# A change to a kernel

A Trainium2 kernel in raw Bass. Each change is traced through the code before it is run; then its result is given, and at the end why.

## The inputs

From the reference program:

~~~python
kernel_name = 'mk_sandwich_d2_jaxref_r8_e8e8c6'
~~~

The reference program's inputs, by name, type and shape:

~~~text
L0_attn_x: float32 [4, 512, 256]
L0_attn_W_in: float32 [1156, 256]
L0_attn_conv_w: float32 [640, 4]
L0_attn_conv_b: float32 [640]
L0_attn_A_log: float32 [4]
L0_attn_dt_bias: float32 [4]
L0_attn_D: float32 [4]
L0_attn_W_out: float32 [256, 512]
L0_ffn_W1: float32 [1024, 256]
L0_ffn_W2: float32 [256, 1024]
L0_ffn_W3: float32 [1024, 256]
L1_attn_memory: float32 [256, 128]
L1_attn_Wq: float32 [1024, 256]
L1_attn_Wk: float32 [1024, 128]
L1_attn_Wv: float32 [1024, 128]
L1_attn_Wo: float32 [256, 1024]
L1_attn_log_beta: float32 [8]
L1_attn_g_state: float32 [256]
L1_attn_b_state: float32 [256]
L1_attn_g_mem: float32 [128]
L1_attn_b_mem: float32 [128]
L1_ffn_ln1_w: float32 [256]
L1_ffn_ln2_w: float32 [256]
L1_ffn_kv_d_w: float32 [256, 64]
L1_ffn_q_d_w: float32 [256, 64]
L1_ffn_k_u_w: float32 [64, 128]
L1_ffn_v_u_w: float32 [64, 256]
L1_ffn_q_u_w: float32 [64, 128]
L1_ffn_rope_k_w: float32 [256, 128]
L1_ffn_rope_q_w: float32 [64, 128]
L1_ffn_o_w: float32 [256, 256]
L1_ffn_sh_gate: float32 [256, 128]
L1_ffn_sh_up: float32 [256, 128]
L1_ffn_sh_down: float32 [128, 256]
L1_ffn_r_gate: float32 [7, 256, 128]
L1_ffn_r_up: float32 [7, 256, 128]
L1_ffn_r_down: float32 [7, 128, 256]
L1_ffn_router_w: float32 [256, 7]
L1_ffn_router_b: float32 [7]
~~~

## The kernel

This version passes the check below. Parts that the changes do not touch are left out, as marked.

~~~python
from contextlib import ExitStack
import itertools
import numpy as np
import concourse.bass as bass
from concourse import mybir
F32 = mybir.dt.float32
BF16 = mybir.dt.bfloat16
ALU = mybir.AluOpType
ACT = mybir.ActivationFunctionType
AX = mybir.AxisListType
P = 128
B, S, D = 4, 512, 256
TPB = S // P
TILES = B * TPB
KD = D // P
DI, DS, NH0 = 512, 64, 4
DCONV = 4
CJ = NH0 + 2
WIN = 2 * DI + 2 * DS + NH0
HID = 1024
HT = HID // P
NHM, NMEM, MD = 8, 256, 128
KN = NMEM // P
STEPS = 3
NHA, HDA, LAT = 16, 16, 64
NG = 4
# ... lines 27 to 30 left out
VEC = {}
# ... lines 32 to 37 left out
NVEC = _at
def at(i, per, n):
    return i * per + n
def norm_stats(dve, src, stats, mv):
    dve.bn_stats(stats, src)
    dve.drain()
    return dve.bn_aggr(mv, stats)
def load_block(nc, T):
    with nc.Block() as block:
        @block.gpsimd
        def _(pool):
            pool.memset(T["half_neg"][:], -0.5)
            pool.memset(T["eps"][:], EPS)
            pool.memset(T["eps_ssm"][:], EPS_SSM)
# ... lines 52 to 59 left out
def layer0_block(nc, T, dram):
    X, ident, tri, vec, w_in, w_out = (T[n] for n in ("X", "ident", "tri", "vec", "w_in", "w_out"))
    w1, w3, had, fly = (T[n] for n in ("w1", "w3", "had", "fly"))
    w2h = T["w2"]
    col = lambda name: vec[:, VEC[name][0]:VEC[name][1]]
    sems = []
    with ExitStack() as ctx:
        def sb(name, shape, dt=F32):
            return ctx.enter_context(nc.sbuf_tensor(name, shape, dt))
        def sem(name):
            sems.append(nc.alloc_semaphore(name=name))
# ... lines 71 to 85 stand in the diff
        expn = sb("m_expn", [P, TPB * NH0])
        den = sb("m_den", [P, TPB * NH0])
        zz = sb("m_zz", [P, TPB * NH0])
        zsq = sb("m_zsq", [P, TPB * NH0])
# ... lines 90 to 97 stand in the diff
        cs_k = sb("m_cs_k", [P, NH0])
        seg = sb("m_seg", [P, NH0, P])
        left = sb("m_left", [P, NH0])
# ... lines 101 to 111 stand in the diff
        ysq = sb("m_ysq", [P, DI])
        ms = sb("m_ms", [P, 1])
        ms_eps = sb("m_ms_eps", [P, 1])
        rms = sb("m_rms", [P, 1])
        yz = sb("m_yz", [P, DI])
        yzT = sb("m_yzT", [P, DI // P, P])
        ostats = sb("m_ostats", [P, 6])
        omv = sb("m_omv", [P, 2])
# ... lines 120 to 139 stand in the diff
            "proj_done", "conv_in_ready", "conv_ready", "silu_ready"))
        dt_done, z_done, z_ready = sem("m_dt_done"), sem("m_z_done"), sem("m_z_ready")
        a_ready, nabs_ready, expn_ready, dA_ready = (sem("m_" + n) for n in (
            "a_ready", "nabs_ready", "expn_ready", "dA_ready"))
        xt_in_psum, xt_ready, bc_in_psum, cb_ready, cs_done, seg_ready, exp_ready = (sem("m_" + n) for n in (
            "xt_in_psum", "xt_ready", "bc_in_psum", "cb_ready", "cs_done", "seg_ready", "exp_ready"))
        xd_ready, xds_ready, W_ready, y_done, st_done, state_ready, yv_ready = (sem("m_" + n) for n in (
            "xd_ready", "xds_ready", "W_ready", "y_done", "st_done", "state_ready", "yv_ready"))
        ms_ready, rms_ready, yz_ready, yzT_in_psum, yzT_ready, o_done, omv_ready, ors_ready, x_ready = (
            sem("m_" + n) for n in ("ms_ready", "rms_ready", "yz_ready", "yzT_in_psum", "yzT_ready", "o_done",
                                    "omv_ready", "ors_ready", "x_ready"))
        fly_ready, had_done, w2h_ready = sem("f_fly_ready"), sem("f_had_done"), sem("f_w2h_ready")
        f_mv_ready, f_rstd_ready, f_xn_ready = sem("f_mv_ready"), sem("f_rstd_ready"), sem("f_xn_ready")
        f_xnT_in_psum, f_xnT_ready = sem("f_xnT_in_psum"), sem("f_xnT_ready")
        gate_done, up_done, gate_ready, hidden_ready = (sem("f_" + n) for n in (
            "gate_done", "up_done", "gate_ready", "hidden_ready"))
        f_o_done, f_omv_ready, f_ors_ready, f_x_ready = (sem("f_" + n) for n in (
            "o_done", "omv_ready", "ors_ready", "x_ready"))
        block = ctx.enter_context(nc.Block())
        def tap(j, k):
            n = P if j < NH0 else DS
            return vec[0:n, VEC["conv_w"][0] + j * DCONV + k:VEC["conv_w"][0] + j * DCONV + k + 1]
        def heads(ap):
            return ap.unsqueeze(2).to_broadcast([ap.shape[0], NH0, P])
        def z_bank(t):
# ... lines 165 to 176 stand in the diff
            for name in LOAD_SMALL:
                sp.dma_start(T[name][:], dram[name]).then_inc(T["s_small"], 16)
            for name in LOAD_SSM:
                sp.dma_start(T[name][:], dram[name]).then_inc(T["s_ssm"], 16)
            sp.dma_start(X[:, TPB:, :], dram["x"][:, TPB:, :]).then_inc(T["s_xs"], 16)
            for name in LOAD_FFN:
                sp.dma_start(T[name][:], dram[name]).then_inc(T["s_ffn"], 16)
            for name in LOAD_MEM:
                sp.dma_start(T[name], dram[name]).then_inc(T["s_mem"], 16)
        @block.vector
        def _(dve):
# ... lines 188 to 204 left out
            def f_row_stats(f):
                dve.wait_ge(x_ready, at(f, TPB, TPB))
                for t in range(TPB):
                    dve.bn_stats(f_stats[:, t, :], X[:, f * TPB + t, :])
                dve.drain()
                for t in range(TPB):
                    last = dve.bn_aggr(f_mv[:, t, :], f_stats[:, t, :])
                last.then_inc(f_mv_ready, 1)
            def f_normed_rows(f):
                dve.wait_ge(f_rstd_ready, f + 1)
                dve.wait_ge(xnT_in_psum, min(f + 2, B))
                for t in range(TPB):
                    last = dve.tensor_scalar(xn[:, t, :], X[:, f * TPB + t, :], f_mv[:, t, 0:1], f_rstd[:, t:t + 1],
                                             ALU.subtract, ALU.mult)
                last.then_inc(f_xn_ready, 1)
# ... lines 220 to 227 left out
            def steps(b):
# ... lines 229 to 251 left out
                dve.tensor_copy(dA_rep[:], dA[:].unsqueeze(2).to_broadcast([P, TPB * NH0, P])).then_inc(dA_ready, 1)
            def convolve(b, *js):
                for j in js:
                    n = P if j < NH0 else DS
                    dve.wait_ge(conv_in_ready, at(b, CJ, j + 1))
# ... lines 257 to 262 left out
            def hide(f, *js):
                for j in js:
                    if f < 0:
                        continue
                    if f == 0 and j == 0:
# ... lines 268 to 285 stand in the diff
            def chunk_sums(b, t):
# ... lines 287 to 329 left out
            def cycle(b):
# ... lines 331 to 374 left out
                f_out(f, 2)
                chunk_out(b, 2)
                f_stats_out(f, 3)
# ... lines 378 to 384 stand in the diff
            dve.wait_ge(a_ready, 1)
# ... lines 386 to 396 stand in the diff
            four = lambda ap: ap.rearrange("p (h q) -> p h q", h=NH0)
            def row_rstd(b):
                pool.wait_ge(mv_ready, b + 1)
                pool.tensor_tensor(var_eps[:], mv[:, :, 1], T["eps"][:, 0:TPB], ALU.add)
                pool.drain()
                pool.tensor_tensor(rstd[:], var_eps[:], T["half_neg"][:, 0:TPB], ALU.pow).then_inc(rstd_ready, 1)
            def f_row_rstd(f):
                pool.wait_ge(f_mv_ready, f + 1)
                pool.tensor_tensor(f_var_eps[:], f_mv[:, :, 1], T["eps"][:, 0:TPB], ALU.add)
                pool.drain()
                pool.tensor_tensor(f_rstd[:], f_var_eps[:], T["half_neg"][:, 0:TPB], ALU.pow).then_inc(f_rstd_ready, 1)
# ... lines 408 to 426 left out
                pool.tensor_tensor(rms[:], ms_eps[:], T["half_neg"][:, 0:1], ALU.pow).then_inc(rms_ready, 1)
            def out_rstd(b, t):
                pool.wait_ge(omv_ready, at(b, TPB, t + 1))
                pool.tensor_tensor(ove[:], omv[:, 1:2], T["eps"][:, 0:1], ALU.add)
                pool.drain()
                pool.tensor_tensor(ors[:], ove[:], T["half_neg"][:, 0:1], ALU.pow).then_inc(ors_ready, 1)
            def f_out_rstd(f, t):
                if f < 0:
                    return
                pool.wait_ge(f_omv_ready, at(f, TPB, t + 1))
                pool.tensor_tensor(f_ove[:, t:t + 1], f_omv[:, t, 1:2], T["eps"][:, 0:1], ALU.add)
                pool.drain()
                pool.tensor_tensor(f_ors[:, t:t + 1], f_ove[:, t:t + 1], T["half_neg"][:, 0:1],
                                   ALU.pow).then_inc(f_ors_ready, 1)
            def cycle(b):
                f, more = b - 1, b + 1 < B
# ... lines 443 to 454 left out
                f_out_rstd(f, 1)
                out_rstd(b, 1)
                gate_rms(b, 3)
                f_out_rstd(f, 2)
# ... lines 459 to 465 stand in the diff
            pool.wait_ge(xn_ready, 1)
            src, to, span = T["w2"], T["fly"], 1
            while span < HT:
                a = src[:].rearrange("p (g two h) d -> p g two (h d)", two=2, h=span)
                o = to[:].rearrange("p (g two h) d -> p g two (h d)", two=2, h=span)
                pool.tensor_tensor(o[:, :, 0, :], a[:, :, 0, :], a[:, :, 1, :], ALU.add)
                last = pool.tensor_tensor(o[:, :, 1, :], a[:, :, 0, :], a[:, :, 1, :], ALU.subtract)
                if 2 * span < HT:
                    pool.drain()
                src, to, span = to, src, 2 * span
# ... lines 476 to 483 stand in the diff
            act.activation(neg_a[:], col("A_log"), ACT.Exp).then_inc(a_ready, 1)
            def columns(b):
                act.wait_ge(xnT_in_psum, b + 1)
                for k in range(KD):
                    last = act.activation(xnT[:, k, :], bank[CS + k][:], ACT.Copy)
                last.then_inc(xnT_ready, 1)
            def f_columns(f):
                act.wait_ge(f_xnT_in_psum, f + 1)
                for k in range(KD):
                    last = act.activation(f_xnT[:, k, :], bank[F_GATE + k][:], ACT.Copy)
                last.then_inc(f_xnT_ready, 1)
            def steps(b):
                act.wait_ge(nabs_ready, b + 1)
                act.activation(expn[:], nabs[:], ACT.Exp).then_inc(expn_ready, 1)
            def conv_columns(b, *js):
                for j in js:
# ... lines 500 to 502 left out
                    act.activation(conv[0:n, j, :], bank[conv_bank(j)][0:n, :], ACT.Identity, scale=tap(j, DCONV - 1),
                                   bias=vec[0:n, VEC["conv_b"][0] + j:VEC["conv_b"][0] + j + 1]).then_inc(conv_in_ready, 1)
            def conv_silu(b, *js):
                for j in js:
                    n = P if j < NH0 else DS
                    act.wait_ge(conv_ready, at(b, CJ, j + 1))
                    act.activation(conv[0:n, j, :], conv[0:n, j, :], ACT.Silu).then_inc(silu_ready, 1)
            def z_silu(b, *ts):
                for t in ts:
                    act.wait_ge(z_done, at(b, TPB, t + 1))
                    act.activation(zs[:, t, :], bank[z_bank(t)][:], ACT.Silu).then_inc(z_ready, 1)
            def open_gate(f, *js):
                for j in js:
                    if f < 0:
                        continue
# ... lines 518 to 524 stand in the diff
                    act.wait_ge(xds_ready, at(b, TPB, t - 1))
                act.activation(xt[:, t % 2, :], bank[TURN][:], ACT.Copy).then_inc(xt_ready, 1)
            def chunk_decay(b, t):
# ... lines 528 to 535 left out
                act.activation(ecs[:, t % 2], bank[CS][0:DS, :].rearrange("p (h q) -> p h q", h=NH0),
                               ACT.Exp).then_inc(exp_ready, 1)
# ... lines 538 to 545 left out
            def weights(b, j):
# ... lines 547 to 549 left out
                act.activation(w2h[:, 2 * j:2 * j + 2, :], bank[j % 2][:], ACT.Copy,
                               scale=float(HID) ** -0.5).then_inc(w2h_ready, 1)
            def cycle(b):
                f, more = b - 1, b + 1 < B
# ... lines 554 to 594 left out
                if more:
                    columns(b + 1)
# ... lines 597 to 604 stand in the diff
            def columns(b):
                pe.wait_ge(xn_ready, b + 1)
                for k in range(KD):
                    for t in range(TPB):
                        last = pe.transpose(bank[CS + k][:, t * P:(t + 1) * P], xn[:, t, k * P:(k + 1) * P], ident[:])
                last.then_inc(xnT_in_psum, 1)
            def f_columns(f):
                pe.wait_ge(f_xn_ready, f + 1)
                if f:
                    pe.wait_ge(f_x_ready, at(f, TPB, 0))
                for k in range(KD):
                    for t in range(TPB):
                        last = pe.transpose(bank[F_GATE + k][:, t * P:(t + 1) * P], xn[:, t, k * P:(k + 1) * P], ident[:])
                last.then_inc(f_xnT_in_psum, 1)
# ... lines 619 to 637 left out
            def project_z(b, *ts):
                for t in ts:
                    pe.wait_ge(conv_in_ready, at(b, CJ, t + 3))
# ... lines 641 to 644 left out
            def f_pair(f, *js):
                for j in js:
                    if f < 0:
                        continue
# ... lines 649 to 668 stand in the diff
                if t == 0:
# ... lines 670 to 679 stand in the diff
                if j == 0:
                    pe.wait_ge(fly_ready, 1)
                elif j >= 2:
                    pe.wait_ge(w2h_ready, j - 1)
                pe.matmul(bank[j % 2][:], had[:], fly[:, 2 * j:2 * j + 2, :], start=True, stop=True).then_inc(had_done, 1)
            def chunk_front(b, t):
                cols = slice(t * P, (t + 1) * P)
                if t == 0:
                    pe.wait_ge(dA_ready, b + 1)
                    pe.wait_ge(silu_ready, at(b, CJ, CJ))
# ... lines 690 to 748 left out
            def cycle(b):
                f, more = b - 1, b + 1 < B
# ... lines 751 to 782 left out
                if more:
                    columns(b + 1)
                chunk_out(b, 3)
            columns(0)
# ... lines 787 to 808 stand in the diff
        rstd = sb("w_rstd", [P, KN])
        mn = sb("w_mn", [P, KN, MD])
        mnT = sb("w_mnT", [P, NMEM])
# ... lines 812 to 893 stand in the diff
FIRST_SLOT, LAST_SLOT = -3, TILES * STEPS - 1 + 9
NPAIR = NHM // 2
PASSES = 4
LANES = 4
UNITS = TILES * STEPS
TOP = 8
# ... lines 900 to 904 left out
        self.first, self.last = self.step == 0, self.step == STEPS - 1
def memory_block(nc, T):
    X, ident, vec, G1, G2, G3 = (T[n] for n in ("X", "ident", "vec", "G1", "G2", "G3"))
    col = lambda name, k: vec[:, VEC[name][0] + k:VEC[name][0] + k + 1]
    with ExitStack() as ctx:
        def sb(name, shape, dt=F32):
            return ctx.enter_context(nc.sbuf_tensor(name, shape, dt))
        def sem(name):
            return ctx.enter_context(nc.semaphore("r_" + name))
        bank = ctx.enter_context(nc.psum_tensor("r_bank", [P, 8, 512], F32))
# ... lines 915 to 917 left out
        big = NHM * NMEM
# ... lines 919 to 925 left out
        room = sb("r_room", [P, LANES, NHM, TOP])
# ... lines 927 to 938 left out
        stats = sb("r_stats", [P, LANES, 6])
        mv = sb("r_mv", [P, LANES, 2])
        var2 = sb("r_var2", [P, LANES])
        rstd = sb("r_rstd", [P, LANES])
        xn = sb("r_xn", [P, 2, D])
# ... lines 944 to 952 left out
        stats_ready, rstd_ready, xn_ready, xnT_in_psum, xnT_ready = (sem(n) for n in (
            "stats_ready", "rstd_ready", "xn_ready", "xnT_in_psum", "xnT_ready"))
# ... lines 955 to 964 left out
        out_done, ostats_ready, ors_ready, x_ready = (sem(n) for n in ("out_done", "ostats_ready", "ors_ready", "x_ready"))
# ... lines 966 to 1096 left out
                pool.tensor_tensor(rstd[:, a.lane:a.lane + 1], v, T["half_neg"][:, 0:1], ALU.pow).then_inc(rstd_ready, 1)
# ... lines 1098 to 1170 left out
                pool.tensor_tensor(ove[:], omv[:, 1:2], T["eps"][:, 0:1], ALU.add)
                pool.drain()
                pool.tensor_tensor(ors[:], ove[:], T["half_neg"][:, 0:1], ALU.pow).then_inc(ors_ready, 1)
# ... lines 1174 to 1296 left out
            def transpose(a, *pairs):
                if not a.live:
                    return
                for p in pairs:
                    if a.m * NPAIR + p >= 2:
                        pe.wait_ge(wT_ready, of_unit(a, NPAIR, p - 1))
                    for _ in range(WARM[p]):
                        pe.matmul(bank[:, TB + p % 2, 0:NMEM], ident[:], G1[:, 0, 0, :], start=True, stop=True)
                    pe.wait_ge(dve_weights, of_unit(a, len(DVE_HEADS), sum(h <= 2 * p + 1 for h in DVE_HEADS)))
                    if any(h // 2 == p for h in ACT_HEADS):
                        pe.wait_ge(act_weights, of_unit(a, len(ACT_HEADS), sum(h <= 2 * p + 1 for h in ACT_HEADS)))
                    for i in range(4):
                        h, piece = 2 * p + i // KN, i % KN
                        last = pe.transpose(bank[:, TB + p % 2, i * P:(i + 1) * P], u[a.lane][:, h, piece * P:(piece + 1) * P],
                                            ident[:])
                    last.then_inc(wT_in_psum, 1)
# ... lines 1313 to 1335 left out
def experts_block(nc, T, out):
    X, ident, vec = T["X"], T["ident"], T["vec"]
    kvq_d, k_pe, q_pe, q_rot, rk_pe, rk_rot = (T[n] for n in ("kvq_d", "k_pe", "q_pe", "q_rot", "rk_pe", "rk_rot"))
    cos_t, sin_t, v_u, o_w = (T[n] for n in ("cos_t", "sin_t", "v_u", "o_w"))
    router, before = T["router"], T["before"]
    gate, up, down = T["gate"], T["up"], T["down"]
    col = lambda name, k: vec[:, VEC[name][0] + k:VEC[name][0] + k + 1]
    HA = HDA + 1
    SLOT = 32
# ... lines 1345 to 1351 left out
    P_COLS = 10 * P
    PARTS = [("k", 0), ("q", 0), ("q", 1), ("k", 1), ("q", 2), ("q", 3)]
# ... lines 1354 to 1377 left out
    with ExitStack() as ctx:
        def sb(name, shape, dt=F32):
            return ctx.enter_context(nc.sbuf_tensor(name, shape, dt))
        def sem(name):
            return ctx.enter_context(nc.semaphore(name))
        banks = ctx.enter_context(nc.psum_tensor("e_banks", [P, 8, 512], F32))
        bank = [banks[:, i, :] for i in range(8)]
        LOOK, TURN, GATE, UP = 0, 4, 6, 7
        stats = sb("e_stats", [P, TPB, 6])
        ostats = sb("e_ostats", [P, TPB, 6])
        mv = sb("e_mv", [P, TPB, 2])
        rstd = sb("e_rstd", [P, TPB])
# ... lines 1390 to 1394 left out
        h_rows = [sb(f"e_h_rows{i}", [P, TPB, D]) for i in range(2)]
        xr = sb("e_xr", [P, TPB, D])
        xT = sb("e_xT", [P, KD, S])
        hT = sb("e_hT", [P, KD, S])
# ... lines 1399 to 1410 stand in the diff
            PT.append(turned[:, c0:c0 + 4 * (TPB - kb) * P].rearrange("p (j q) -> p j q", j=4))
        OT = sb("e_OT", [P, S])
        den = sb("e_den", [P, TPB, 4, 1])
        AO = sb("e_AO", [P, TPB, D])
        AOT = sb("e_AOT", [P, KD, S])
        act_gate = sb("e_act_gate", [P, 2, S])
        squares = act_gate[:].rearrange("p a (t d) -> p (a t) d", d=D)
        hidden = AOT
# ... lines 1419 to 1440 left out
        def gate_bank(b, e):
            return GATE if b + 1 < B or e % 2 == 0 else 0
        def up_bank(b, e):
            return UP if b + 1 < B or e % 2 == 0 else 1
# ... lines 1445 to 1539 left out
            def hide(b, e):
                dve.wait_ge(R["up_done"], at(b, NEXP, e + 1))
                dve.wait_ge(R["gated"], at(b, NEXP, e + 1))
                dve.tensor_tensor(hidden[:, e % 2, :], bank[up_bank(b, e)], act_gate[:, e % 2, :],
                                  ALU.mult).then_inc(R["hidden"], 1)
# ... lines 1545 to 1782 left out
            def open_gate(b, e):
                act.wait_ge(R["gate_done"], at(b, NEXP, e + 1))
                if e >= 2:
                    act.wait_ge(R["hidden"], at(b, NEXP, e - 1))
                act.activation(act_gate[:, e % 2, :], bank[gate_bank(b, e)], ACT.Tanh, scale=0.5).then_inc(R["act_gate"], 1)
# ... lines 1788 to 2086 left out
LOAD_SSM = ("w_in", "w_out")
LOAD_FFN = ("w1", "w3", "w2", "had")
LOAD_MEM = ("memory", "wq", "wk", "wv", "wo")
# ... lines 2090 to 2092 left out
def program(nc, dram, shapes, out, upto=4):
    T = {}
    def place(ctx, names):
        for name in names:
            T[name] = ctx.enter_context(nc.sbuf_tensor(name, list(shapes[name]), F32))
    with ExitStack() as keep:
        for name in ("s_x", "s_xs", "s_small", "s_ssm", "s_ffn", "s_mem", "s_moe", "s_exp", "s_out"):
            T[name] = keep.enter_context(nc.semaphore(name))
        T["X"] = keep.enter_context(nc.sbuf_tensor("X", [P, TILES, D], F32))
        for name in ("half_neg", "eps", "eps_ssm"):
            T[name] = keep.enter_context(nc.sbuf_tensor(name, [P, 2 * NHM], F32))
        place(keep, LOAD_SMALL)
        widths = [int(np.prod(shapes[name][1:])) for name in LOAD_MEM]
        T["mem_arena"] = keep.enter_context(nc.sbuf_tensor("mem_arena", [P, sum(widths)], F32))
# ... lines 2107 to 2128 stand in the diff
            @block.sync
            def _(sp):
                if upto < 4:
                    for b in range(B):
                        sp.dma_start(out.rearrange("b (t p) d -> p b t d", p=P)[:, b],
                                     T["X"][:, b * TPB:(b + 1) * TPB, :]).then_inc(T["s_out"], 16)
                sp.wait_ge(T["s_out"], 16 * B)
                sp.wait_ge(T["s_mem"], 16 * len(LOAD_MEM))
# ... lines 2137 to 2140 left out
def shape_constants():
    f = np.float32
    ident = np.eye(P, dtype=f)
# ... lines 2144 to 2159 left out
    before = np.zeros((P, NR, NEXP), f)
# ... lines 2161 to 2166 left out
def lay_out(i):
# ... lines 2168 to 2171 left out
    vec = np.zeros((P, NVEC), np.float32)
# ... lines 2173 to 2200 left out
    def pack(w, first, swap=False, paired=False):
# ... lines 2202 to 2249 left out
~~~

## The check

Each version is built for the chip and then run in the instruction-level simulator with its race detector on. The run must end, and the outputs must be finite and agree with the reference within bounds. A version can fail by a data race, a semaphore race, a deadlock, NaN or inf, wrong values, a read of memory that it has not written, or a refusal by the build. The simulator fills memory that was never written with NaN and refuses most reads of bytes that still belong to an earlier tile. The race detector takes semaphore waits and drains, with what follows from them, as order. Queue order serves between TensorE's matmuls and transposes, except in the row-tile case below; on another engine it does not order a compute instruction's write after an earlier compute instruction's read, whatever the distance. It also counts as data races, when nothing orders them, two engines on one PSUM bank and 32-partition quadrant, reads included; two matmuls from different row tiles of one tiling mode into one bank and quadrant; and two Pool instructions in which different Q7 cores both read or both write the same 16 partitions, the cores being counted from each operand's start partition. A wait on an engine's compute instruction covers its earlier compute instructions. Most reads of SBUF or PSUM bytes last written under another tensor's name are refused, padding included.

## Change 1, to the kernel above

~~~diff
--- before.py
+++ after.py
@@ -71,15 +71,23 @@
             return sems[-1]
         bank = [ctx.enter_context(nc.psum_tensor(f"m_bank{i}", [P, 512], F32)) for i in range(8)]
         F_GATE, F_UP, CS, BC, TURN, Y, ST, O = range(8)
+        room = T["arena"]
+        conv = room[:, 0:CJ * S].rearrange("p (j s) -> p j s", j=CJ)
+        at0 = CJ * S
+        zs = room[:, at0:at0 + TPB * DI].rearrange("p (t d) -> p t d", t=TPB)
+        at0 += TPB * DI
+        dA_rep = room[:, at0:at0 + TPB * NH0 * P].rearrange("p (r q) -> p r q", q=P)
+        at0 += TPB * NH0 * P
+        xt, xd, xds, skip, W = (room[:, at0 + i * 2 * DI:at0 + (i + 1) * 2 * DI].rearrange("p (t d) -> p t d", t=2)
+                                for i in range(5))
+        W = W.rearrange("p t (h q) -> p t h q", h=NH0)
         stats = sb("m_stats", [P, TPB, 6])
         mv = sb("m_mv", [P, TPB, 2])
         var_eps = sb("m_var_eps", [P, TPB])
         rstd = sb("m_rstd", [P, TPB])
-        xn = sb("m_xn", [P, TPB, D])
+        xn = T["m_xn"]
         xnT = sb("m_xnT", [P, KD, S])
         conv_in = sb("m_conv_in", [P, CJ, S + DCONV - 1])
-        conv = sb("m_conv", [P, CJ, S])
-        zs = sb("m_zs", [P, TPB, DI])
         neg_a = sb("m_neg_a", [P, NH0])
         dt_raw = sb("m_dt_raw", [P, TPB, NH0])
         nabs = sb("m_nabs", [P, TPB * NH0])
@@ -90,8 +98,6 @@
         poly = sb("m_poly", [P, TPB * NH0])
         dt = sb("m_dt", [P, TPB, NH0])
         dA = sb("m_dA", [P, TPB * NH0])
-        dA_rep = sb("m_dA_rep", [P, TPB * NH0, P])
-        xt = sb("m_xt", [P, 2, DI])
         Bt = sb("m_Bt", [P, 2, DS])
         CBm = sb("m_CBm", [P, P])
         diag = sb("m_diag", [P, NH0, P])
@@ -101,11 +107,7 @@
         decay = sb("m_decay", [P, NH0, P])
         el = sb("m_el", [P, NH0])
         ecs = sb("m_ecs", [DS, 2, NH0, P])
-        W = sb("m_W", [P, 2, NH0, P])
-        xd = sb("m_xd", [P, 2, DI])
         dst = sb("m_dst", [P, NH0])
-        xds = sb("m_xds", [P, 2, DI])
-        skip = sb("m_skip", [P, 2, DI])
         Ce = sb("m_Ce", [DS, 2, NH0, P])
         state = sb("m_state", [DS, DI])
         yv = sb("m_yv", [P, DI])
@@ -120,20 +122,20 @@
         ove = sb("m_ove", [P, 1])
         ors = sb("m_ors", [P, 1])
         onorm = sb("m_onorm", [P, D])
-        f_stats = sb("f_stats", [P, TPB, 6])
-        f_mv = sb("f_mv", [P, TPB, 2])
-        f_var_eps = sb("f_var_eps", [P, TPB])
-        f_rstd = sb("f_rstd", [P, TPB])
-        f_xnT = sb("f_xnT", [P, KD, S])
-        act_gate = sb("f_act_gate", [P, 2, S])
-        half = sb("f_hidden", [P, HT // 2, S])
+        f_stats = T["f_stats"]
+        f_mv = T["f_mv"]
+        f_var_eps = T["f_var_eps"]
+        f_rstd = T["f_rstd"]
+        f_xnT = T["f_xnT"]
+        act_gate = T["f_act_gate"]
+        half = T["f_hidden"]
         fly_s = fly[:].rearrange("p (j two) d -> p j (two d)", two=2)
         hidden = [fly_s[:, j, :] if j < HT // 2 else half[:, j - HT // 2, :] for j in range(HT)]
-        f_ostats = sb("f_ostats", [P, 6])
-        f_omv = sb("f_omv", [P, TPB, 2])
-        f_ove = sb("f_ove", [P, TPB])
-        f_ors = sb("f_ors", [P, TPB])
-        f_onorm = sb("f_onorm", [P, D])
+        f_ostats = T["f_ostats"]
+        f_omv = T["f_omv"]
+        f_ove = T["f_ove"]
+        f_ors = T["f_ors"]
+        f_onorm = T["f_onorm"]
         mv_ready, rstd_ready, xn_ready = sem("m_mv_ready"), sem("m_rstd_ready"), sem("m_xn_ready")
         xnT_in_psum, xnT_ready = sem("m_xnT_in_psum"), sem("m_xnT_ready")
         proj_done, conv_in_ready, conv_ready, silu_ready = (sem("m_" + n) for n in (
@@ -165,12 +167,6 @@
             return (CS, BC, Y, ST)[t]
         def conv_bank(j):
             return (Y, ST, CS, BC, Y, ST)[j]
-        def gate_bank(f, j):
-            return F_GATE if f + 1 < B or j % 2 == 0 else 2
-        def up_bank(f, j):
-            return F_UP if f + 1 < B or j % 2 == 0 else 3
-        def out_bank(f, t):
-            return t % 2 if f + 1 < B else 4 + t
         @block.sync
         def _(sp):
             sp.dma_start(X[:, 0:TPB, :], dram["x"][:, 0:TPB, :]).then_inc(T["s_x"], 16)
@@ -268,18 +264,18 @@
                         dve.wait_ge(had_done, HT // 2)
                     dve.wait_ge(up_done, at(f, HT, j + 1))
                     dve.wait_ge(gate_ready, at(f, HT, j + 1))
-                    dve.tensor_tensor(hidden[j], bank[up_bank(f, j)][:], act_gate[:, j % 2, :],
+                    dve.tensor_tensor(hidden[j], bank[F_UP][:], act_gate[:, j % 2, :],
                                       ALU.mult).then_inc(hidden_ready, 1)
             def f_stats_out(f, t):
                 if f < 0:
                     return
                 dve.wait_ge(f_o_done, at(f, TPB, t + 1))
-                norm_stats(dve, bank[out_bank(f, t)][:, 0:D], f_ostats[:], f_omv[:, t, :]).then_inc(f_omv_ready, 1)
+                norm_stats(dve, bank[t % 2][:, 0:D], f_ostats[:], f_omv[:, t, :]).then_inc(f_omv_ready, 1)
             def f_out(f, t):
                 if f < 0:
                     return
                 dve.wait_ge(f_ors_ready, at(f, TPB, t + 1))
-                dve.tensor_scalar(f_onorm[:], bank[out_bank(f, t)][:, 0:D], f_omv[:, t, 0:1], f_ors[:, t:t + 1],
+                dve.tensor_scalar(f_onorm[:], bank[t % 2][:, 0:D], f_omv[:, t, 0:1], f_ors[:, t:t + 1],
                                   ALU.subtract, ALU.mult)
                 dve.drain()
                 dve.tensor_tensor(X[:, f * TPB + t, :], X[:, f * TPB + t, :], f_onorm[:], ALU.add).then_inc(f_x_ready, 1)
@@ -378,7 +374,8 @@
                 chunk_stats(b, 3)
                 f_out(f, 3)
                 chunk_out(b, 3)
-                f_row_stats(b)
+                if more:
+                    f_row_stats(b)
             row_stats(0)
             normed_rows(0)
             dve.wait_ge(T["s_small"], 16 * len(LOAD_SMALL))
@@ -386,11 +383,6 @@
             dve.tensor_scalar(neg_a[:], neg_a[:], -1.0, None, ALU.mult)
             for b in range(B):
                 cycle(b)
-            f_normed_rows(B - 1)
-            hide(B - 1, *range(HT))
-            for t in range(TPB):
-                f_stats_out(B - 1, t)
-                f_out(B - 1, t)
         @block.gpsimd
         def _(pool):
             skip_h = col("skip")
@@ -459,7 +451,8 @@
                 out_rstd(b, 2)
                 f_out_rstd(f, 3)
                 out_rstd(b, 3)
-                f_row_rstd(b)
+                if more:
+                    f_row_rstd(b)
             row_rstd(0)
             pool.wait_ge(T["s_small"], 16 * len(LOAD_SMALL))
             pool.wait_ge(T["s_ffn"], 16 * len(LOAD_FFN))
@@ -476,8 +469,6 @@
             last.then_inc(fly_ready, 1)
             for b in range(B):
                 cycle(b)
-            for t in range(TPB):
-                f_out_rstd(B - 1, t)
         @block.scalar
         def _(act):
             act.wait_ge(T["s_small"], 16 * len(LOAD_SMALL))
@@ -518,7 +509,7 @@
                     act.wait_ge(gate_done, at(f, HT, j + 1))
                     if j >= 2:
                         act.wait_ge(hidden_ready, at(f, HT, j - 1))
-                    act.activation(act_gate[:, j % 2, :], bank[gate_bank(f, j)][:], ACT.Silu).then_inc(gate_ready, 1)
+                    act.activation(act_gate[:, j % 2, :], bank[F_GATE][:], ACT.Silu).then_inc(gate_ready, 1)
             def chunk_rows(b, t):
                 act.wait_ge(xt_in_psum, at(b, TPB, t + 1))
                 if t >= 2:
@@ -597,8 +588,6 @@
             columns(0)
             for b in range(B):
                 cycle(b)
-            f_columns(B - 1)
-            open_gate(B - 1, *range(HT))
         @block.tensor
         def _(pe):
             pe.wait_ge(T["s_small"], 16 * len(LOAD_SMALL))
@@ -649,20 +638,16 @@
                     hs = slice(j * P, (j + 1) * P)
                     if j == 0:
                         pe.wait_ge(f_xnT_ready, f + 1)
-                    elif f + 1 < B:
+                    else:
                         pe.wait_ge(gate_ready, at(f, HT, j))
-                    elif j >= 2:
-                        pe.wait_ge(gate_ready, at(f, HT, j - 1))
                     for k in range(KD):
-                        last = pe.matmul(bank[gate_bank(f, j)][:], w1[:, k, hs], f_xnT[:, k, :], start=k == 0,
+                        last = pe.matmul(bank[F_GATE][:], w1[:, k, hs], f_xnT[:, k, :], start=k == 0,
                                          stop=k == KD - 1)
                     last.then_inc(gate_done, 1)
-                    if f + 1 < B and j:
+                    if j:
                         pe.wait_ge(hidden_ready, at(f, HT, j))
-                    elif j >= 2:
-                        pe.wait_ge(hidden_ready, at(f, HT, j - 1))
                     for k in range(KD):
-                        last = pe.matmul(bank[up_bank(f, j)][:], w3[:, k, hs], f_xnT[:, k, :], start=k == 0,
+                        last = pe.matmul(bank[F_UP][:], w3[:, k, hs], f_xnT[:, k, :], start=k == 0,
                                          stop=k == KD - 1)
                     last.then_inc(up_done, 1)
             def f_rows(f, t):
@@ -670,10 +655,10 @@
                     pe.wait_ge(hidden_ready, at(f, HT, HT))
                     if f == 0:
                         pe.wait_ge(w2h_ready, HT // 2)
-                elif t >= 2 and f + 1 < B:
+                elif t >= 2:
                     pe.wait_ge(f_x_ready, at(f, TPB, t - 1))
                 for j in range(HT):
-                    last = pe.matmul(bank[out_bank(f, t)][:, 0:D], hidden[j][:, t * P:(t + 1) * P], w2h[:, j, :],
+                    last = pe.matmul(bank[t % 2][:, 0:D], hidden[j][:, t * P:(t + 1) * P], w2h[:, j, :],
                                      start=j == 0, stop=j == HT - 1)
                 last.then_inc(f_o_done, 1)
             def weights(j):
@@ -787,22 +772,23 @@
             pe.wait_ge(T["s_ssm"], 16 * len(LOAD_SSM))
             for b in range(B):
                 cycle(b)
-            pe.wait_ge(x_ready, at(B, TPB, 0))
-            f_columns(B - 1)
-            f_pair(B - 1, *range(HT))
-            for t in range(TPB):
-                f_rows(B - 1, t)
     return sems
-def memory_weights_block(nc, T):
-    memory, wq, wk, wv, wo, ident, vec, G1, G2, G3 = (T[n] for n in (
-        "memory", "wq", "wk", "wv", "wo", "ident", "vec", "G1", "G2", "G3"))
+def join_block(nc, T):
+    X, ident, vec, w1, w3, fly, G1, G2, G3 = (T[n] for n in ("X", "ident", "vec", "w1", "w3", "fly", "G1", "G2", "G3"))
+    memory, wq, wk, wv, wo = (T[n] for n in ("memory", "wq", "wk", "wv", "wo"))
+    w2h = T["w2"]
+    xn, f_stats, f_mv, f_var_eps, f_rstd, f_xnT, act_gate, half, f_ostats, f_omv, f_ove, f_ors, f_onorm = (T[n] for n in (
+        "m_xn", "f_stats", "f_mv", "f_var_eps", "f_rstd", "f_xnT", "f_act_gate", "f_hidden", "f_ostats", "f_omv", "f_ove",
+        "f_ors", "f_onorm"))
     col = lambda name: vec[:, VEC[name][0]:VEC[name][1]]
+    first = (B - 1) * TPB
     with ExitStack() as ctx:
         def sb(name, shape, dt=F32):
             return ctx.enter_context(nc.sbuf_tensor(name, shape, dt))
         def sem(name):
             return ctx.enter_context(nc.semaphore(name))
         bank = [ctx.enter_context(nc.psum_tensor(f"w_bank{i}", [P, 512], F32)) for i in range(8)]
+        F_GATE, F_UP, KEYS, VALUES, G_AT = 0, 2, 4, 6, 4
         stats = sb("w_stats", [P, KN, 6])
         mv = sb("w_mv", [P, KN, 2])
         var_eps = sb("w_var_eps", [P, KN])
@@ -812,82 +798,224 @@
         beta = sb("w_beta", [P, NHM])
         KT = sb("w_KT", [P, NHM, NMEM])
         VT = sb("w_VT", [P, NHM, NMEM])
+        fly_s = fly[:].rearrange("p (j two) d -> p j (two d)", two=2)
+        hidden = [fly_s[:, j, :] if j < HT // 2 else half[:, j - HT // 2, :] for j in range(HT)]
         mv_ready, rstd_ready, mn_ready, mnT_in_psum, mnT_ready, beta_ready, half_beta, kv_done, kt_ready, vt_ready = (
             sem("w_" + n) for n in ("mv_ready", "rstd_ready", "mn_ready", "mnT_in_psum", "mnT_ready", "beta_ready",
                                     "half_beta", "kv_done", "kt_ready", "vt_ready"))
         g_done, act_out, dve_out = sem("w_g_done"), sem("w_act_out"), sem("w_dve_out")
+        f_mv_ready, f_rstd_ready, f_xn_ready, f_xnT_in_psum, f_xnT_ready = (
+            sem("j_" + n) for n in ("f_mv_ready", "f_rstd_ready", "f_xn_ready", "f_xnT_in_psum", "f_xnT_ready"))
+        gate_done, up_done, gate_ready, hidden_ready, o_done, omv_ready, ors_ready, x_ready = (
+            sem("j_" + n) for n in ("gate_done", "up_done", "gate_ready", "hidden_ready", "o_done", "omv_ready", "ors_ready",
+                                    "x_ready"))
         products = [(G, h) for h in range(NHM) for G in (G1, G2, G3)]
         block = ctx.enter_context(nc.Block())
+        def kv_bank(j, kind):
+            return (KEYS if kind == "k" else VALUES) + j % 2
+        def g_bank(n):
+            return G_AT + n % 4
+        def out_bank(t):
+            return t
         @block.vector
         def _(dve):
-            dve.wait_ge(T["s_mem"], 16 * len(LOAD_MEM))
-            for r in range(KN):
-                dve.bn_stats(stats[:, r, :], memory[:, r, :])
-            dve.drain()
-            for r in range(KN):
-                last = dve.bn_aggr(mv[:, r, :], stats[:, r, :])
-            last.then_inc(mv_ready, 1)
-            dve.wait_ge(rstd_ready, 1)
-            for r in range(KN):
-                last = dve.tensor_scalar(mn[:, r, :], memory[:, r, :], mv[:, r, 0:1], rstd[:, r:r + 1], ALU.subtract,
-                                         ALU.mult)
-            last.then_inc(mn_ready, 1)
-            dve.wait_ge(beta_ready, 1)
-            dve.tensor_scalar(beta[:], beta[:], 0.5, None, ALU.mult).then_inc(half_beta, 1)
-            for j in range(NHM // 2):
+            def f_row_stats():
+                for t in range(TPB):
+                    dve.bn_stats(f_stats[:, t, :], X[:, first + t, :])
+                dve.drain()
+                for t in range(TPB):
+                    last = dve.bn_aggr(f_mv[:, t, :], f_stats[:, t, :])
+                last.then_inc(f_mv_ready, 1)
+            def f_normed_rows():
+                dve.wait_ge(f_rstd_ready, 1)
+                for t in range(TPB):
+                    last = dve.tensor_scalar(xn[:, t, :], X[:, first + t, :], f_mv[:, t, 0:1], f_rstd[:, t:t + 1],
+                                             ALU.subtract, ALU.mult)
+                last.then_inc(f_xn_ready, 1)
+            def memory_stats():
+                dve.wait_ge(T["s_mem"], 16 * len(LOAD_MEM))
+                for r in range(KN):
+                    dve.bn_stats(stats[:, r, :], memory[:, r, :])
+                dve.drain()
+                for r in range(KN):
+                    last = dve.bn_aggr(mv[:, r, :], stats[:, r, :])
+                last.then_inc(mv_ready, 1)
+            def memory_rows():
+                dve.wait_ge(rstd_ready, 1)
+                for r in range(KN):
+                    last = dve.tensor_scalar(mn[:, r, :], memory[:, r, :], mv[:, r, 0:1], rstd[:, r:r + 1], ALU.subtract,
+                                             ALU.mult)
+                last.then_inc(mn_ready, 1)
+                dve.wait_ge(beta_ready, 1)
+                dve.tensor_scalar(beta[:], beta[:], 0.5, None, ALU.mult).then_inc(half_beta, 1)
+            def hide(j):
+                dve.wait_ge(up_done, j + 1)
+                dve.wait_ge(gate_ready, j + 1)
+                dve.tensor_tensor(hidden[j], bank[F_UP + j % 2][:], act_gate[:, j % 2, :], ALU.mult).then_inc(hidden_ready, 1)
+            def memory_values(j):
                 dve.wait_ge(kv_done, 2 * j + 2)
-                dve.tensor_copy(VT[:, 2 * j:2 * j + 2, :], bank[2 * j + 1][:]).then_inc(vt_ready, 1)
-            for n, (G, h) in enumerate(products):
-                if n % 2:
-                    dve.wait_ge(g_done, n + 1)
-                    dve.tensor_copy(G[:, h, :, :], bank[n % 8][:]).then_inc(dve_out, 1)
+                dve.tensor_copy(VT[:, 2 * j:2 * j + 2, :], bank[kv_bank(j, "v")][:]).then_inc(vt_ready, 1)
+            def product(n):
+                G, h = products[n]
+                dve.wait_ge(g_done, n + 1)
+                dve.tensor_copy(G[:, h, :, :], bank[g_bank(n)][:]).then_inc(dve_out, 1)
+            def f_stats_out(t):
+                dve.wait_ge(o_done, t + 1)
+                norm_stats(dve, bank[out_bank(t)][:, 0:D], f_ostats[:], f_omv[:, t, :]).then_inc(omv_ready, 1)
+            def f_out(t):
+                dve.wait_ge(ors_ready, t + 1)
+                dve.tensor_scalar(f_onorm[:], bank[out_bank(t)][:, 0:D], f_omv[:, t, 0:1], f_ors[:, t:t + 1],
+                                  ALU.subtract, ALU.mult)
+                dve.drain()
+                dve.tensor_tensor(X[:, first + t, :], X[:, first + t, :], f_onorm[:], ALU.add).then_inc(x_ready, 1)
+            f_row_stats()
+            memory_stats()
+            f_normed_rows()
+            memory_rows()
+            memory_values(0)
+            hide(0)
+            memory_values(1)
+            hide(1)
+            memory_values(2)
+            hide(2)
+            memory_values(3)
+            for j in range(3, HT):
+                hide(j)
+                product(2 * j - 5)
+            for t in range(TPB):
+                f_stats_out(t)
+                product(11 + 2 * t)
+                f_out(t)
+            for n in range(19, len(products), 2):
+                product(n)
         @block.gpsimd
         def _(pool):
+            half_neg, eps = T["half_neg"], T["eps"]
+            pool.wait_ge(f_mv_ready, 1)
+            pool.tensor_tensor(f_var_eps[:], f_mv[:, :, 1], eps[:, 0:TPB], ALU.add)
+            pool.drain()
+            pool.tensor_tensor(f_rstd[:], f_var_eps[:], half_neg[:, 0:TPB], ALU.pow).then_inc(f_rstd_ready, 1)
             pool.wait_ge(mv_ready, 1)
-            pool.tensor_tensor(var_eps[:], mv[:, :, 1], T["eps"][:, 0:KN], ALU.add)
+            pool.tensor_tensor(var_eps[:], mv[:, :, 1], eps[:, 0:KN], ALU.add)
             pool.drain()
-            pool.tensor_tensor(rstd[:], var_eps[:], T["half_neg"][:, 0:KN], ALU.pow).then_inc(rstd_ready, 1)
+            pool.tensor_tensor(rstd[:], var_eps[:], half_neg[:, 0:KN], ALU.pow).then_inc(rstd_ready, 1)
+            for t in range(TPB):
+                pool.wait_ge(omv_ready, t + 1)
+                pool.tensor_tensor(f_ove[:, t:t + 1], f_omv[:, t, 1:2], eps[:, 0:1], ALU.add)
+                pool.drain()
+                pool.tensor_tensor(f_ors[:, t:t + 1], f_ove[:, t:t + 1], half_neg[:, 0:1], ALU.pow).then_inc(ors_ready, 1)
         @block.scalar
         def _(act):
-            act.activation(beta[:], col("log_beta"), ACT.Exp).then_inc(beta_ready, 1)
-            act.wait_ge(mnT_in_psum, 1)
-            act.activation(mnT[:], bank[0][:, 0:NMEM], ACT.Identity, scale=col("g_mem"),
-                           bias=col("b_mem")).then_inc(mnT_ready, 1)
-            act.wait_ge(half_beta, 1)
-            for j in range(NHM // 2):
+            def memory_keys(j):
+                if j == 0:
+                    act.wait_ge(half_beta, 1)
                 act.wait_ge(kv_done, 2 * j + 1)
                 for i in range(2):
-                    last = act.activation(KT[:, 2 * j + i, :], bank[2 * j][:, i * NMEM:(i + 1) * NMEM], ACT.Copy,
+                    last = act.activation(KT[:, 2 * j + i, :], bank[kv_bank(j, "k")][:, i * NMEM:(i + 1) * NMEM], ACT.Copy,
                                           scale=beta[:, 2 * j + i:2 * j + i + 1])
                 last.then_inc(kt_ready, 1)
-            for n, (G, h) in enumerate(products):
-                if n % 2 == 0:
-                    act.wait_ge(g_done, n + 1)
-                    act.activation(G[:, h, :, :], bank[n % 8][:], ACT.Copy).then_inc(act_out, 1)
+            def open_gate(j):
+                act.wait_ge(gate_done, j + 1)
+                if j >= 2:
+                    act.wait_ge(hidden_ready, j - 1)
+                act.activation(act_gate[:, j % 2, :], bank[F_GATE + j % 2][:], ACT.Silu).then_inc(gate_ready, 1)
+            def product(n):
+                G, h = products[n]
+                act.wait_ge(g_done, n + 1)
+                act.activation(G[:, h, :, :], bank[g_bank(n)][:], ACT.Copy).then_inc(act_out, 1)
+            act.activation(beta[:], col("log_beta"), ACT.Exp).then_inc(beta_ready, 1)
+            act.wait_ge(f_xnT_in_psum, 1)
+            for k in range(KD):
+                last = act.activation(f_xnT[:, k, :], bank[F_GATE + k][:], ACT.Copy)
+            last.then_inc(f_xnT_ready, 1)
+            act.wait_ge(mnT_in_psum, 1)
+            act.activation(mnT[:], bank[KEYS][:, 0:NMEM], ACT.Identity, scale=col("g_mem"),
+                           bias=col("b_mem")).then_inc(mnT_ready, 1)
+            open_gate(0)
+            memory_keys(0)
+            open_gate(1)
+            memory_keys(1)
+            open_gate(2)
+            memory_keys(2)
+            open_gate(3)
+            memory_keys(3)
+            for j in range(4, HT):
+                product(2 * j - 8)
+                open_gate(j)
+            for n in range(8, len(products), 2):
+                product(n)
         @block.tensor
         def _(pe):
-            pe.wait_ge(mn_ready, 1)
-            for r in range(KN):
-                last = pe.transpose(bank[0][:, r * P:(r + 1) * P], mn[:, r, :], ident[:])
-            last.then_inc(mnT_in_psum, 1)
-            pe.wait_ge(mnT_ready, 1)
-            for j in range(NHM // 2):
-                for w, b in ((wk, 2 * j), (wv, 2 * j + 1)):
+            def pair(j):
+                hs = slice(j * P, (j + 1) * P)
+                if j >= 2:
+                    pe.wait_ge(gate_ready, j - 1)
+                for k in range(KD):
+                    last = pe.matmul(bank[F_GATE + j % 2][:], w1[:, k, hs], f_xnT[:, k, :], start=k == 0, stop=k == KD - 1)
+                last.then_inc(gate_done, 1)
+                if j >= 2:
+                    pe.wait_ge(hidden_ready, j - 1)
+                for k in range(KD):
+                    last = pe.matmul(bank[F_UP + j % 2][:], w3[:, k, hs], f_xnT[:, k, :], start=k == 0, stop=k == KD - 1)
+                last.then_inc(up_done, 1)
+            def keys_and_values(j):
+                if j >= 2:
+                    pe.wait_ge(kt_ready, j - 1)
+                    pe.wait_ge(vt_ready, j - 1)
+                for w, kind in ((wk, "k"), (wv, "v")):
                     for i in range(2):
                         h = 2 * j + i
-                        last = pe.matmul(bank[b][:, i * NMEM:(i + 1) * NMEM], w[:, h * P:(h + 1) * P], mnT[:],
+                        last = pe.matmul(bank[kv_bank(j, kind)][:, i * NMEM:(i + 1) * NMEM], w[:, h * P:(h + 1) * P], mnT[:],
                                          start=True, stop=True)
                     last.then_inc(kv_done, 1)
-            pe.wait_ge(kt_ready, NHM // 2)
-            pe.wait_ge(vt_ready, NHM // 2)
-            for n, (G, h) in enumerate(products):
-                if n >= 8:
-                    pe.wait_ge(dve_out if n % 2 else act_out, (n - 8) // 2 + 1)
+            def product(n):
+                G, h = products[n]
+                if n == 0:
+                    pe.wait_ge(kt_ready, NHM // 2)
+                    pe.wait_ge(vt_ready, NHM // 2)
+                elif n >= 4:
+                    pe.wait_ge(dve_out if n % 2 else act_out, (n - 4) // 2 + 1)
                 for piece in range(2):
                     lhs = (wq if G is G1 else VT)[:, h, piece * P:(piece + 1) * P]
                     rhs = wo[:, h, :] if G is G3 else KT[:, h, :]
-                    last = pe.matmul(bank[n % 8][:, piece * NMEM:(piece + 1) * NMEM], lhs, rhs, start=True, stop=True)
+                    last = pe.matmul(bank[g_bank(n)][:, piece * NMEM:(piece + 1) * NMEM], lhs, rhs, start=True, stop=True)
                 last.then_inc(g_done, 1)
+            def f_rows(t):
+                if t == 0:
+                    pe.wait_ge(hidden_ready, HT)
+                for j in range(HT):
+                    last = pe.matmul(bank[out_bank(t)][:, 0:D], hidden[j][:, t * P:(t + 1) * P], w2h[:, j, :],
+                                     start=j == 0, stop=j == HT - 1)
+                last.then_inc(o_done, 1)
+            pe.wait_ge(f_xn_ready, 1)
+            for k in range(KD):
+                for t in range(TPB):
+                    last = pe.transpose(bank[F_GATE + k][:, t * P:(t + 1) * P], xn[:, t, k * P:(k + 1) * P], ident[:])
+            last.then_inc(f_xnT_in_psum, 1)
+            pe.wait_ge(mn_ready, 1)
+            for r in range(KN):
+                last = pe.transpose(bank[KEYS][:, r * P:(r + 1) * P], mn[:, r, :], ident[:])
+            last.then_inc(mnT_in_psum, 1)
+            pe.wait_ge(f_xnT_ready, 1)
+            pair(0)
+            pe.wait_ge(mnT_ready, 1)
+            keys_and_values(0)
+            pair(1)
+            keys_and_values(1)
+            pair(2)
+            keys_and_values(2)
+            pair(3)
+            keys_and_values(3)
+            for j in range(4, HT):
+                pair(j)
+                product(2 * j - 8)
+                product(2 * j - 7)
+            for t in range(TPB):
+                f_rows(t)
+                product(8 + 2 * t)
+                product(9 + 2 * t)
+            for n in range(16, len(products)):
+                product(n)
 WARM = (1, 1, 1, 1)
 DVE_HEADS = (0, 1, 2, 3, 4, 5, 6, 7)
 ACT_HEADS = ()
@@ -1399,12 +1527,17 @@
         lat = sb("e_lat", [P, S])
         part_a = sb("e_part_a", [P, 2, S])
         part_b = sb("e_part_b", [P, 2, S])
-        KT = sb("e_KT", [P, NG // 2, S])
-        QT = sb("e_QT", [P, NG, S])
-        V = sb("e_V", [P, TPB, NHA, SLOT])
+        room = T["arena"]
+        rows_p = room[:, 0:4 * P_COLS].rearrange("p (j q) -> p j q", j=4)
+        at0 = 4 * P_COLS
+        KT = room[:, at0:at0 + NG // 2 * S].rearrange("p (g s) -> p g s", s=S)
+        at0 += NG // 2 * S
+        QT = room[:, at0:at0 + NG * S].rearrange("p (g s) -> p g s", s=S)
+        at0 += NG * S
+        seen = room[:, at0:at0 + 4 * S].rearrange("p (j s) -> p j s", s=S)
+        at0 += 4 * S
+        V = room[:, at0:at0 + TPB * NHA * SLOT].rearrange("p (t h c) -> p t h c", t=TPB, h=NHA)
         NM = sb("e_NM", [P, TPB, 4])
-        seen = sb("e_seen", [P, 4, S])
-        rows_p = sb("e_rows_p", [P, 4, P_COLS])
         turned = T["mem_arena"][:, 0:4 * P_COLS]
         PT = []
         for kb, c0 in enumerate((0, 16 * P, 28 * P, 36 * P)):
@@ -2107,22 +2240,27 @@
         for name, at0, width in zip(LOAD_MEM, itertools.accumulate(widths, initial=0), widths):
             view = T["mem_arena"][:, at0:at0 + width]
             T[name] = view.rearrange("p (a b) -> p a b", a=shapes[name][1]) if len(shapes[name]) == 3 else view
+        big = NHM * KN * NMEM
+        T["arena"] = keep.enter_context(nc.sbuf_tensor("arena", [P, 3 * big], F32))
         with ExitStack() as layer0:
-            place(layer0, ("w_in", "w_out") + LOAD_FFN)
+            place(layer0, LOAD_FFN)
             T["fly"] = layer0.enter_context(nc.sbuf_tensor("fly", [P, HT, D], F32))
-            load_block(nc, T)
-            if upto >= 1:
+            for name, shape in (("m_xn", (TPB, D)), ("f_stats", (TPB, 6)), ("f_mv", (TPB, 2)), ("f_var_eps", (TPB,)),
+                                ("f_rstd", (TPB,)), ("f_xnT", (KD, S)), ("f_act_gate", (2, S)),
+                                ("f_hidden", (HT // 2, S)), ("f_ostats", (6,)), ("f_omv", (TPB, 2)), ("f_ove", (TPB,)),
+                                ("f_ors", (TPB,)), ("f_onorm", (D,))):
+                T[name] = layer0.enter_context(nc.sbuf_tensor(name, [P, *shape], F32))
+            with ExitStack() as scan:
+                place(scan, LOAD_SSM)
+                load_block(nc, T)
                 done = layer0_block(nc, T, dram)
+            for i, pieces in enumerate((KD, KN, KN)):
+                T[f"G{i + 1}"] = T["arena"][:, i * big:(i + 1) * big].rearrange("p (h k n) -> p h k n", h=NHM, k=pieces)
+            join_block(nc, T)
         place(keep, LOAD_MOE + LOAD_EXP)
-        if upto >= 1:
-            nc.clear_and_free_semaphores(done)
+        nc.clear_and_free_semaphores(done)
         load_experts_block(nc, T, dram)
-        if upto >= 3:
-            with ExitStack() as memory:
-                for name, pieces in (("G1", KD), ("G2", KN), ("G3", KN)):
-                    T[name] = memory.enter_context(nc.sbuf_tensor(name, [P, NHM, pieces, NMEM], F32))
-                memory_weights_block(nc, T)
-                memory_block(nc, T)
+        memory_block(nc, T)
         if upto >= 4:
             experts_block(nc, T, out)
         with nc.Block() as block:
~~~

### Trace

1. The hunks in order, without judgement.
 - layer0_block buffers: conv, zs, dA_rep, xt, xd, xds, skip and W become views of `T["arena"]`. xn and all f_ tensors come from T.
 - layer0_block banks: gate_bank, up_bank and out_bank go, and F_GATE, F_UP and t % 2 stay.
 - The f = B-1 epilogue leaves all engines. `f_row_stats(b)` and `f_row_rstd(b)` run only if more.
 - memory_weights_block becomes join_block. It holds the last FFN quarter and the memory weights, banks 0-3 against 4-7, and 13 new j_ semaphores.
 - experts_block: rows_p, KT, QT, seen and V become arena views.
 - program: adds the arena, a nested scan stack, G1-G3 as arena views, and a later clear of `done`.

2. Do the arena views fit? The arena has 3*8*2*256 = 12288 floats. Layer 0 uses conv 3072, zs 2048, dA_rep 2048 and 5*1024 = 5120, which is 12288. Experts use 5120 + 1024 + 2048 + 2048 + 2048 = 12288. G1-G3 use 4096 each. Every layout ends exactly at the end. Each phase trades 48 KiB of own tensors for the 48 KiB arena. Join adds about 18 KiB of w_ tensors after w_in, w_out and all m_ tensors but m_xn are freed. Peak space does not grow.

3. Names: could a read meet another tensor's bytes? Views in the arena all carry the name "arena", so G, conv and V are not foreign to each other. m_xn, f_xnT, fly, w1, w3 and w2 stay allocated in the layer0 stack through join_block, so `w2h` and `hidden` keep their writers' names. Padding in V after a G phase belongs to the same name.

4. Layer 0 after the removal. In every cycle f = b-1 <= 2, so f + 1 < B always held and the old helpers gave F_GATE, F_UP and t % 2. The remaining waits are the same as the old true branches. f_mv_ready now gets increments for b = 0, 1, 2, and `f_row_rstd` waits for 1, 2, 3. Both sides are guarded by `more`, so the counts match. The removed `x_ready` wait on PE protected m_bank reuse before the epilogue; that work now sits in another Block, after the block's end.

5. Join banks, first trips. Transposes go to banks 0 and 1, ACT copies them, and `pe.wait_ge(f_xnT_ready, 1)` precedes pair(0) (gate 0, up 2) and pair(1) (gate 1, up 3). The memory transpose is in bank 4, and `mnT_ready` precedes keys_and_values(0) on banks 4 and 6. Trip 1 uses 5 and 7. Trip 2 returns to 4 and 6 after kt_ready >= 1 and vt_ready >= 1. Trip 3 waits for 2 and 2. pair(2) waits gate_ready >= 1 for bank 0 and hidden_ready >= 1 for bank 2. Each reader is done before the rewrite.

6. Product banks 4 + n % 4. n = 0 waits for kt_ready 4 and vt_ready 4, which empties banks 4 to 7. n = 4 waits act_out >= 1 (product 0), n = 5 waits dve_out >= 1 (product 1), and n = 23 waits dve_out >= 10 (product 19). n and n-4 have the same parity, so the right engine is named. ACT evacuates 0, 2, 4, 6 and then 8 to 22. DVE evacuates 1, 3, 5, 7, 9 in the j loop, 11, 13, 15, 17 in the t loop, then 19, 21, 23. None is missed or doubled, and order is ascending.

7. Out banks 0 to 3. f_rows(0) waits hidden_ready >= 8. hide(7) itself waited for gate_ready 8, so ACT's reads of banks 0 and 1 and DVE's of 2 and 3 are over. Each t has its own bank, so DVE reading bank t and PE writing bank t+1 do not collide by bank.

8. Deadlock question, start. DVE does f stats and memory stats, then waits on Pool, which serves f_rstd before rstd in the same order. ACT gives beta first, and DVE's half_beta comes before any DVE wait for kv_done. PE's pair(0) needs f_xnT; kv(0) needs mnT, which ACT produces before open_gate(0). ACT order gate 0, keys 0, gate 1, keys 1 follows PE order pair 0, kv 0, pair 1, kv 1. open_gate(2) needs hidden_ready 1, made by hide(0), which precedes memory_values(1). This part moves.

9. Middle trips. DVE j = 3: hide(3), then product(1) needs g_done 2. PE's pair(4) needs gate_ready 3 and hidden_ready 3, both before; product(0) needs vt_ready 4, from memory_values(3), before hide(3). DVE j = 5: product(5) needs PE pair(6), with hidden_ready 5 from hide(4), and product(4) with act_out 1. DVE j = 7: product(9) needs f_rows(0) with hidden_ready 8 from hide(7), just before it, and dve_out 3, product 5.

10. Last trips. t = 0: product(11) needs dve_out 4 (product 7). t = 3: product(17) needs g_done 18; PE waits dve_out 7, which is product 13, done at t = 1, and act_out 7, which is product 12. ACT's evens never wait on DVE after open_gate(7). No cycle appears.

11. Same-engine reuse on DVE. f_ostats is rewritten at t+1 after bn_aggr(t) read it: f_out(t) waited ors_ready t+1, which Pool raised after omv_ready t+1, so the read is complete. f_onorm is rewritten in f_out(t+1) after the add of f_out(t): norm_stats(t+1) has a `dve.drain()` between. X is rewritten by f_out(0) after f_normed_rows read it: f_xn_ready leads through PE and o_done back to DVE. act_gate waits hidden_ready j-1 before its slot returns. f_omv, f_ove and f_ors have a column per t.

12. Do reads see their writes? f_normed_rows reads f_mv after f_rstd_ready, whose Pool producer waited on f_mv_ready. beta goes ACT, DVE, ACT with waits on both hands. wk, wv, wq and wo reach PE through mn_ready, raised after DVE's wait for all five s_mem loads. X, w2h and fly come from the previous Block; the printed code crosses blocks this way for X and the G tensors too.

13. Semaphores: layer 0 holds 55, T has 9, join 26, about 90 against the 256 on the core, of which some are reserved. Names differ (f_ against j_ and w_). The clear of `done` comes after join, and no join wait touches those. Operands: Pool touches only SBUF, and matmul outputs stay within 512 fp32 of one bank. The two start=True halves of a bank write disjoint columns, and nothing accumulates across them.

14. Weighing: no fault was found. The riskiest new access is f_rows writing banks 0 to 3 while gate and up data were there; `pe.wait_ge(hidden_ready, HT)` closes it. The next is product n = 4 onward, closed by the parity wait. Left-out lines might use a removed helper, but nothing printed shows that. The forecast is a pass.

Verdict before the run: it passes the check (chance of passing: 88 in 100).

### Result

The version passed the check. It also gave the right result on a Trainium2 chip.

## Why change 1 passed

A near version failed with a semaphore race:

~~~text
SemaphoreRace: PE (I-3314) waits for semaphore $124 j_f_xn_ready >= 1 but is not ordered after Pool (I-3101) (cleared it to 0), which can make it false again: on hardware the wait may pass before that, after it, or never.
~~~

From that version to this one:

~~~diff
--- before.py
+++ after.py
@@ -2257,7 +2257,7 @@
             for i, pieces in enumerate((KD, KN, KN)):
                 T[f"G{i + 1}"] = T["arena"][:, i * big:(i + 1) * big].rearrange("p (h k n) -> p h k n", h=NHM, k=pieces)
-            nc.clear_and_free_semaphores(done)
             join_block(nc, T)
         place(keep, LOAD_MOE + LOAD_EXP)
+        nc.clear_and_free_semaphores(done)
         load_experts_block(nc, T, dram)
         memory_block(nc, T)
~~~

The easiest place to break was the reuse of semaphore numbers between layer 0 and `join_block`. The near version ran `nc.clear_and_free_semaphores(done)` directly before `join_block(nc, T)`. The message says that PE waits on `$124 j_f_xn_ready >= 1` and is not ordered after Pool (I-3101), which cleared that semaphore to 0. So `$124` was, likely, one of the 55 semaphores in `done`: freed, then handed to `sem("j_" + n)` while nothing ordered the clear before PE's wait. The wait could have passed on an old layer 0 count.

This version puts the clear after `join_block` and after `place(keep, LOAD_MOE + LOAD_EXP)`. While join allocates its 26 semaphores, the 55 are still held, so no join semaphore can share a number with them, and Pool has no clear in front of join's waits. The price is 9 + 55 + 26 = 90 held at once, under the 256 on the core, of which some are reserved. After the clear, `load_experts_block` still stands before `memory_block`; that it supplies the order for later reuse is likely, since its body is not printed.

The deciding rule, that a clear must be ordered with a wait on the same semaphore, comes from the check and the message. The banks hold by `pe.wait_ge(hidden_ready, HT)` and the parity wait on `dve_out` or `act_out`.

The trace in hindsight. The forecast was right. Steps 5 to 10 decided it, with counts that recompute; the 55, 9 and 26 of step 13 do too.

Step 10 is false in "ACT's evens never wait on DVE after open_gate(7)": they wait on `g_done`, and PE reaches product(10) only after product(9) has waited for `dve_out` 3. No cycle follows.

Step 13 touched the real risk but closed it thinly. "Names differ" and "no join wait touches those" do not protect: in the near version the names differed too, and a freed number was reused. What protects is that the 55 are still held during join.

Step 14 ranked the banks as riskiest. The result settles its open doubt about a removed helper in left-out lines.

To carry over. When a new block is put beside a `clear_and_free_semaphores`, check whether its semaphores can take the freed numbers and whether anything orders the clear before their first use, on every engine; different names show nothing.
